# A change to a kernel

A Trainium2 kernel in raw Bass. Each change is traced through the code before it is run; then its result is given, and at the end why.

## The inputs

From the reference program:

~~~python
kernel_name = 'mk_xattn_ffn_d1_seqx_r4_7472c3'
~~~

The reference program's inputs, by name, type and shape:

~~~text
x: float32 [64, 128, 512]
ctx_2048: float32 [64, 128, 512]
L0_xattn_Wq: float32 [512, 2048]
L0_xattn_Wk: float32 [512, 512]
L0_xattn_Wv: float32 [512, 512]
L0_xattn_Wo: float32 [2048, 512]
L0_xattn_q_norm_w: float32 [128]
L0_xattn_k_norm_w: float32 [128]
L0_ffn_gate_w: float32 [12, 512]
L0_ffn_w1: float32 [12, 64, 512]
L0_ffn_w2: float32 [12, 512, 64]
L0_ffn_w3: float32 [12, 64, 512]
~~~

## The kernel

This version passes the check below. Parts that the changes do not touch are left out, as marked.

~~~python
from contextlib import ExitStack
import numpy as np
import concourse.bass as bass
from concourse import mybir
from concourse.alu_op_type import AluOpType as ALU
NB, SEQ, HID = 64, 128, 512
NH, NG, HD = 16, 4, 128
HPG = NH // NG
NC = HID // 128
NU = NB * NG
T = NB * SEQ
E, F = 12, 64
CAP = -(-T * 5 // (4 * E))
NT = -(-CAP // 128)
assert CAP % NT == 0
CP = NT * 128
STRIDE = 2 * CP
LIST1 = E * STRIDE
ROWS = LIST1 + E * CP
BIG = 1 << 20
# ... lines 21 to 27 stand in the diff
    with ExitStack() as ctx:
        def sb(name, shape, dt=f32):
# ... lines 30 to 41 stand in the diff
        d_join = [sem("d_joined_even"), sem("d_joined_odd")]
        d_join0 = [sem("d_joined_0"), sem("d_joined_1")]
        d_w13 = [sem(f"d_w13_{i}") for i in range(2)]
# ... lines 45 to 60 stand in the diff
        CNT = [(NT + 1) // 2, NT // 2]
        PAIRS = E // 2
        def join(eng, e):
            n = eng.value_load(first_n[0:1, e:e + 1], min_val=0, max_val=CAP)
            eng.dma_start(table_d[bass.ds(n + e * STRIDE, CP), :],
                          table_d[LIST1 + e * CP:LIST1 + (e + 1) * CP, :]).then_inc(
                              d_join0[e] if e < 2 else d_join[e % 2], 16)
        @block.sync
        def _(sp):
# ... lines 70 to 76 stand in the diff
                sp.dma_start(from_i[i][0:FULL, :, :], entries(j, i)).then_inc(d_from[i], 16)
            def load_to(j, i):
# ... lines 79 to 90 stand in the diff
            for i in range(2):
                load_w13(0, i)
                load_w2(0, i)
            sp.wait_ge(s_n, 1)
            join(sp, 0)
            join(sp, 2)
            sp.wait_ge(s_z, 4)
            sp.wait_ge(d_join0[0], 16)
            load_from(0, 0)
            join(sp, 4)
            sp.wait_ge(d_join0[1], 16)
            load_from(0, 1)
            for e in range(6, E, 2):
                join(sp, e)
            for i in range(2):
# ... lines 106 to 112 stand in the diff
            with sp.Fori(0, PAIRS - 2) as j:
                for i in range(2):
                    ahead_3(j, i)
                    ahead_2(j, i)
            ahead_3(PAIRS - 2, 0)
            ahead_2(PAIRS - 2, 0)
            ahead_2(PAIRS - 2, 1)
        @block.gpsimd
        def _(pool):
            def gather(j, i):
                wait_apart(pool, (d_from[i], 16 * j + 16), (xg_used[i], j))
                for t in range(NT):
# ... lines 125 to 131 stand in the diff
                for t in range(NT):
                    wait_apart(pool, (yev_done[t % 2], CNT[t % 2] * e + t // 2 + 1))
                    nc.gpsimd.indirect_dma_start(
                        out=out, out_offset=bass.IndirectOffsetOnAxis(ap=to_i[i][:, t, 0:1], axis=0),
                        in_=yb[i][:, t, :], in_offset=None, compute_op=ALU.add).then_inc(d_add[i], 16)
            for tile in from_i + to_i:
                nc.gpsimd.memset(tile[:, :, 1], 0)
                nc.gpsimd.iota(tile[:, :, 0], pattern=[[1, NT]], base=T, channel_multiplier=NT).then_inc(s_z, 1)
            for i in range(2):
                nc.gpsimd.memset(xg[i][:, :, :], 0.0).then_inc(s_z, 1)
            pool.wait_ge(s_z, 6)
            for e in range(3):
                gather(e // 2, e % 2)
            for e in range(2):
                gather((e + 3) // 2, (e + 3) % 2)
                scatter_add(0, e)
            with pool.Fori(1, PAIRS - 2) as j:
                for i in range(2):
                    gather(j + 1 + i, 1 - i)
                    scatter_add(j, i)
            gather(PAIRS - 1, 1)
            for e in range(E - 4, E):
                scatter_add(e // 2, e % 2)
            for i in range(2):
                pool.wait_ge(d_add[i], 16 * NT * PAIRS)
        @block.tensor
# ... lines 158 to 165 stand in the diff
                                                 xg[i][:, t, c * 128:(c + 1) * 128], ident[:, :])
                    tr.then_inc(tr_done, 1)
            def up(j, i):
                e = 2 * j + i
                pe.wait_ge(tr_done, NT * (e + 1))
                pe.sem_inc(xg_used[i], 1)
                pe.wait_ge(d_w13[i], 16 * (j + 1))
                for k, (lo, hi) in enumerate(HALF):
                    pe.wait_ge(ev_done, NT * e + hi // 128)
                    wait(pe, g_done, 2 * e)
                    for c in range(NC):
                        mm = nc.tensor.matmul(H_B[k][:, 0:hi - lo], w13_s[i][:, c, :], xgT[:, c, lo:hi],
                                              start=(c == 0), stop=(c == NC - 1))
# ... lines 179 to 186 stand in the diff
                        for q in range(2):
# ... lines 188 to 197 stand in the diff
                    up(j + i, 1 - i)
                down(j, i)
            nc.tensor.matmul(pb[0][:, 0:2 * E], ones_b[:, :], macc[:, :], start=True, stop=True).then_inc(s_tot, 1)
            transposes(0, 0)
            up(0, 0)
            step(0, 0)
            step(0, 1)
            with pe.Fori(1, PAIRS - 1) as j:
                step(j, 0)
                step(j, 1)
            step(PAIRS - 1, 0)
            step(PAIRS - 1, 1, more=False)
        def weigh_outputs(eng, scaled, p, j, i, between=None):
            e = 2 * j + i
            wait(eng, d_to[i], 16 * j + 16)
            wait(eng, d_add[i], 16 * NT * j)
            for n, t in enumerate(range(p, NT, 2)):
                eng.wait_ge(y_done[p], CNT[p] * e + n + 1)
                scaled(yb[i][:, t, :], Y_B[t % 3][:, :], to_i[i][:, t, 1:2].bitcast(f32)).then_inc(yev_done[p], 1)
                if between and n == 1:
# ... lines 218 to 248 stand in the diff
            with act.Fori(1, PAIRS - 1) as j:
                step(j, 0)
                step(j, 1)
            step(PAIRS - 1, 0)
            step(PAIRS - 1, 1, more=False)
        @block.vector
# ... lines 255 to 261 stand in the diff
                                            ALU.mult).then_inc(g_done, 1)
            def silu(j, i):
                e = 2 * j + i
# ... lines 265 to 274 stand in the diff
                weigh_outputs(dve, lambda o, x, w: nc.vector.tensor_scalar(o, x, w, None, ALU.mult), 1, j, i)
                if more:
                    silu(j + i, 1 - i)
            dve.wait_ge(s_tot, 1)
            nc.vector.tensor_scalar(tot[:, :], pb[0][:, 0:E], float(CAP), None, ALU.min).then_inc(s_min, 1)
            dve.wait_ge(s_min, 1)
            nc.vector.tensor_copy(first_n[:, :], tot[:, :]).then_inc(s_n, 1)
            products(0, 0)
            silu(0, 0)
            step(0, 0)
            step(0, 1)
            with dve.Fori(1, PAIRS - 1) as j:
                step(j, 0)
                step(j, 1)
            step(PAIRS - 1, 0)
            step(PAIRS - 1, 1, more=False)
def build(nc, x, xT, cT, wq, wk, wv, wo, qw, kw, gateT, w13, w2T, out):
    f32, f32r, bf16, i32, u32 = (mybir.dt.float32, mybir.dt.float32r, mybir.dt.bfloat16,
                                 mybir.dt.int32, mybir.dt.uint32)
    ACT = mybir.ActivationFunctionType
    AX = mybir.AxisListType
    xn2_d = nc.dram_tensor("xn2_scratch", (T, HID), f32, kind="Internal").ap()
    table_d = nc.dram_tensor("token_table", (ROWS, 2), i32, kind="Internal").ap()
    def wait(eng, sem, n, apart=False):
        if isinstance(n, int) and n <= 0:
            return
        if apart:
            wait_apart(eng, (sem, n))
        else:
            eng.wait_ge(sem, n)
    def wait_apart(eng, *pairs):
        with ExitStack() as regs:
            values = []
            for s, n in pairs:
                if not isinstance(n, int):
                    reg = regs.enter_context(eng.register(f"wait_{s.name}_{nc.next_id()}"))
                    eng.reg_add(reg, n, 0)
                    n = reg
                values.append((s, n))
            eng.wait_ge(s_const, 1)
            for s, n in values:
                if not (isinstance(n, int) and n <= 0):
                    eng.wait_ge(s, n)
    keep = ExitStack()
    with keep:
        def sem(name):
            return keep.enter_context(nc.semaphore(name))
        def psum(name):
            return keep.enter_context(nc.psum_tensor(name, [128, 512], f32))
        ident = keep.enter_context(nc.sbuf_tensor("ident", [128, 128], f32))
        ones_b = keep.enter_context(nc.sbuf_tensor("ones_b", [128, 128], bf16))
        macc = keep.enter_context(nc.sbuf_tensor("macc", [128, 2 * E], bf16))
        pb = [psum(f"pb{i}") for i in range(8)]
        s_table, s_const = sem("s_table_scattered"), sem("s_const")
        with ExitStack() as ctx:
            def sb(name, shape, dt=f32):
                return ctx.enter_context(nc.sbuf_tensor(name, shape, dt))
            wqp = [sb(f"wq_{p}", [128, NC, NH * HD], f32r) for p in ("hi", "lo")]
            wkvp = [sb(f"wkv_{p}", [128, 2, NC, NG * HD], f32r) for p in ("hi", "lo")]
            wop = [sb(f"wo_{p}", [128, NH, HID], f32r) for p in ("hi", "lo")]
            xp = [sb(f"x_{p}", [128, NC, 128], f32r) for p in ("hi", "lo")]
            cp = [sb(f"c_{p}", [128, NC, 128], f32r) for p in ("hi", "lo")]
            qp = [sb(f"q_{p}", [128, HPG, 128], f32r) for p in ("hi", "lo")]
            k_parts = sb("k_parts", [128, NG, 2, 128], f32r)
            kp = [k_parts[:, :, p, :] for p in range(2)]
            vp = [sb(f"v_{p}", [128, NG, HD], f32r) for p in ("hi", "lo")]
            ptp = [sb(f"pt_{p}", [128, HPG, 128], f32r) for p in ("hi", "lo")]
            otp = [sb(f"ot_{p}", [128, HPG, 128], f32r) for p in ("hi", "lo")]
            work = sb("work", [128, 8, 512])
            q_nat, probs, k_nat, xn2 = (work[:, i, :] for i in range(4))
            raw, x_stat, x_res = (work[:, i, :] for i in range(4, 7))
            junk = work[:, 7, :].rearrange("p (h t) -> p h t", h=4)
            xn2T = k_nat
            tri = sb("tri", [128, 128], bf16)
            gate = sb("gate", [128, NC, E])
            iota12 = sb("iota12", [128, E])
            mean_w = sb("mean_w", [128, 128])
            sentinel = sb("sentinel", [128, NT, 2], i32)
            small = sb("small", [128, 160])
            at = [0]
# ... lines 355 to 368 left out
            dst, tokf, entry = sm(2, i32), sm(1), sm(4, i32)
# ... lines 370 to 377 left out
            df_done, e10_done, den_done, w0_done, w1_done = (sem(n) for n in (
# ... lines 379 to 412 left out
            def lot_parts(l):
                kind, n = LOTS[l]
                cols = slice(n * 128, (n + 1) * 128)
                if kind in "kv":
                    return [w[:, "kv".index(kind), :, cols] for w in wkvp]
                if kind == "q":
                    return [w[:, :, cols] for w in wqp]
# ... lines 420 to 425 left out
            def _(sp):
# ... lines 427 to 450 left out
                for l, (kind, n) in enumerate(LOTS):
# ... lines 452 to 458 left out
                    cols = slice(n * 128, (n + 1) * 128)
                    src = (wo[cols, :] if kind == "o" else wq_v[:, :, cols] if kind == "q"
                           else wkv_v["kv".index(kind)][:, :, cols])
                    sp.dma_start(stage(l), src).then_inc(d_w[l % NST], 16)
                sp.wait_ge(s_const, 1)
                sp.dma_start(table_d[LIST1:, :].rearrange("(e p t) o -> p e (t o)", p=128, t=NT),
                             sentinel[:, :, :].rearrange("p t o -> p (t o)")[:, None, :].broadcast_to(
                                 [128, E, 2 * NT])).then_inc(d_sent, 16)
                sp.dma_start(out[T:T + CP, :], x.rearrange("b t n -> (b t) n")[0:CP, :]).then_inc(d_sent, 16)
# ... lines 468 to 482 left out
                with sp.Fori(2, NB - 1) as b:
                    body(b)
                body(NB - 1, last=True)
                store_x1(NB - 1)
                store_xn2(NB - 1)
                sp.wait_ge(d_x1, 16 * NB)
                sp.wait_ge(d_xn2, 16 * NB)
                sp.wait_ge(d_sent, 32)
            @block.tensor
            def _(pe):
# ... lines 493 to 571 left out
                def attend(b, g):
# ... lines 573 to 578 left out
                    for n, (a, b_) in enumerate(PARTS):
# ... lines 580 to 582 left out
                def out_project(b, g, h):
# ... lines 584 to 589 left out
                    for n, (a, b_) in enumerate(PARTS):
# ... lines 591 to 663 left out
                with pe.Fori(2, NB - 1) as b:
                    body(b)
                body(NB - 1, last=True)
                attend(NB - 1, NG - 1)
                for h in range(HPG):
                    out_project(NB - 1, NG - 1, h)
                transpose_x(NB - 1, last=True)
                route(NB - 1)
                positions(NB - 1, last=True)
            @block.scalar
            def _(act):
                raw_v = raw.rearrange("p (c t) -> p c t", c=NC)
                def split_c(b):
                    wait(act, d_c, 16 * (b + 1))
                    wait(act, v_done, b)
                    nc.scalar.copy(cp[0][:, :, :], raw_v).then_inc(c_hi, 1)
                def split_x(b):
                    wait(act, d_x, 16 * (b + 1))
                    wait(act, q_done, 4 * b)
                    nc.scalar.copy(xp[0][:, :, :], raw_v).then_inc(x_hi, 1)
                def copy_k(b):
# ... lines 685 to 687 left out
                    nc.scalar.copy(k_nat, Q_B[:, :]).then_inc(k_cp, 1)
# ... lines 689 to 695 left out
                def split_v(b):
                    wait(act, v_done, b + 1)
                    wait(act, ot_done, 4 * b)
                    nc.scalar.copy(vp[0][:, :, :], V_B[:, :].rearrange("p (g t) -> p g t", g=NG)).then_inc(v_hi, 1)
                def copy_q(b, g):
# ... lines 701 to 704 left out
                    nc.scalar.copy(q_nat, Q_B[:, :]).then_inc(q_cp, 1)
                def split_q(b, g):
# ... lines 707 to 709 left out
                    nc.scalar.copy(qp[0][:, :, :], QT_B[:, :].rearrange("p (h t) -> p h t", h=HPG)).then_inc(q_hi, 1)
                def copy_s2(b, g):
                    u = 4 * b + g
                    wait(act, pt_done, u)
                    for k, done in enumerate((sc_half, sc_done)):
                        wait(act, done, u + 1)
                        nc.scalar.copy(probs[:, 256 * k:256 * k + 256].rearrange("p (h t) -> p h t", h=2),
# ... lines 717 to 726 left out
                def split_p(b, g):
# ... lines 728 to 730 left out
                    nc.scalar.copy(ptp[0][:, :, :], PT_B[:, :].rearrange("p (h t) -> p h t", h=HPG)).then_inc(pt_hi, 1)
                def split_o(b, g):
# ... lines 733 to 735 left out
                    nc.scalar.copy(otp[0][:, :, :], OT_B[:, :].rearrange("p (h t) -> p h t", h=HPG)).then_inc(ot_hi, 1)
# ... lines 737 to 740 left out
                def copy_xt(b, keys_after=True):
# ... lines 742 to 744 left out
                    nc.scalar.copy(xn2T, V_B[:, :]).then_inc(xt_cp, 1)
                for l, (kind, n) in enumerate(LOTS):
# ... lines 747 to 750 left out
                    nc.scalar.copy(lot_parts(l)[0], stage(l)).then_inc(w_hi, 1)
# ... lines 752 to 788 left out
                with act.Fori(2, NB - 1) as b:
                    body(b)
                body(NB - 1, last=True)
                split_o(NB - 1, NG - 1)
                copy_xt(NB - 1, keys_after=False)
                exp_diff(NB - 1)
            @block.vector
            def _(dve):
                def minus(part, whole):
                    return nc.vector.tensor_tensor(part[1], whole, part[0].bitcast(f32), ALU.subtract)
                nc.vector.memset(mean_w[:, :], 1.0 / HID).then_inc(s_mw, 1)
# ... lines 800 to 804 left out
                nc.vector.tensor_tensor(wqk, qw_s, kw_s, ALU.mult).then_inc(wqk_done, 1)
# ... lines 806 to 823 left out
                def square_k(b):
# ... lines 825 to 827 left out
                    for g in range(NG):
                        kk = k_nat[:, g * 128:(g + 1) * 128]
                        sq = nc.vector.tensor_tensor_reduce(out=junk[:, g, :], in0=kk, in1=kk, scale=1.0, scalar=0.0,
                                                            op0=ALU.mult, op1=ALU.add, accum_out=k_ssq[:, g:g + 1])
                    sq.then_inc(k_sq, 1)
                def scale_k(b):
                    wait(dve, k_r, b + 1)
                    kv = k_nat.rearrange("p (g t) -> p g t", g=NG)
                    nc.vector.tensor_tensor(kv, kv, k_rms[:, :, None].broadcast_to([128, NG, 128]),
                                            ALU.mult).then_inc(k_sc, 1)
                def split_k(b):
                    wait(dve, k_hi, b + 1)
                    nc.vector.scalar_tensor_tensor(out=kp[1], in0=view(Q_B), scalar=wqk,
                                                   in1=kp[0].bitcast(f32), op0=ALU.mult,
                                                   op1=ALU.subtract).then_inc(k_lo, 1)
# ... lines 843 to 845 left out
                def square_q(b, g):
# ... lines 847 to 851 left out
                    for h in range(HPG):
                        qq = q_nat[:, h * 128:(h + 1) * 128]
                        sq = nc.vector.tensor_tensor_reduce(out=junk[:, h, :], in0=qq, in1=qq, scale=1.0, scalar=0.0,
                                                            op0=ALU.mult, op1=ALU.add, accum_out=q_ssq[:, h:h + 1])
# ... lines 856 to 859 left out
                def maxima(b, g):
# ... lines 861 to 874 left out
                    nc.vector.scalar_tensor_tensor(out=nmax, in0=smax, scalar=-1.0, in1=q_rms,
                                                   op0=ALU.mult, op1=ALU.mult).then_inc(nm_done, 1)
                def normalise(b, g):
# ... lines 878 to 880 left out
                    nc.vector.reciprocal(rsums, psums).then_inc(rs_done, 1)
                    wait(dve, rs_done, u + 1)
                    pv = probs.rearrange("p (h t) -> p h t", h=HPG)
                    nc.vector.tensor_tensor(pv, pv, rsums[:, :, None].broadcast_to([128, HPG, 128]),
                                            ALU.mult).then_inc(p_done, 1)
# ... lines 886 to 902 left out
                def norm2(b):
# ... lines 904 to 906 left out
                    nc.vector.tensor_scalar(xn2, x_res, mv_2[:, 0:1], rstd_2, ALU.subtract,
                                            ALU.mult).then_inc(xn2_done, 1)
# ... lines 909 to 911 left out
                def choose(b):
# ... lines 913 to 919 left out
                    nc.vector.tensor_tensor(diff, top8[:, 1:2], top8[:, 0:1], ALU.subtract).then_inc(df_done, 1)
# ... lines 921 to 926 left out
                def count(b):
                    wait(dve, pos_done, b + 1)
                    wait(dve, p2, b)
                    nc.vector.tensor_tensor(posm, OT_B[:, 0:2 * E], mask, ALU.mult).then_inc(pm, 1)
                    wait(dve, mac, b + 1)
                    nc.vector.tensor_tensor(macc[:, :], macc[:, :], mask, ALU.add).then_inc(mac, 1)
                def place(b):
                    wait(dve, e10_done, b + 1)
                    nc.vector.tensor_scalar(den, e10, 1.0, None, ALU.add).then_inc(den_done, 1)
                    wait(dve, pm, b + 1)
                    nc.vector.tensor_reduce(pos2, posm.rearrange("p (k e) -> p k e", k=2), AX.X,
                                            ALU.add).then_inc(p2, 1)
                    wait(dve, den_done, b + 1)
                    wait(dve, s_table, 32 * b)
                    nc.vector.reciprocal(entry_t[:, 0, 1:2].bitcast(f32), den).then_inc(w0_done, 1)
                    wait(dve, p2, b + 1)
                    nc.vector.tensor_scalar(over, pos2, float(CAP), float(BIG), ALU.is_ge, ALU.mult).then_inc(ov, 1)
                    wait(dve, w0_done, b + 1)
                    nc.vector.tensor_tensor(entry_t[:, 1, 1:2].bitcast(f32), entry_t[:, 0, 1:2].bitcast(f32), e10,
                                            ALU.mult).then_inc(w1_done, 1)
                    wait(dve, ov, b + 1)
                    nc.vector.tensor_tensor(over, over, pos2, ALU.add).then_inc(ovb, 1)
                    wait(dve, tok_n, b)
                    nc.vector.tensor_copy(entry_t[:, :, 0], tokf.broadcast_to([128, 2])).then_inc(tok_i, 1)
                    wait(dve, ovb, b + 1)
                    nc.vector.scalar_tensor_tensor(out=over[:, 0:1], in0=idxf[:, 0:1], scalar=float(STRIDE),
                                                   in1=over[:, 0:1], op0=ALU.mult, op1=ALU.add)
                    nc.vector.scalar_tensor_tensor(out=over[:, 1:2], in0=idxf[:, 1:2], scalar=float(CP),
                                                   in1=over[:, 1:2], op0=ALU.mult, op1=ALU.add).then_inc(d0, 1)
                    wait(dve, tok_i, b + 1)
                    nc.vector.tensor_scalar(tokf, tokf, 128.0, None, ALU.add).then_inc(tok_n, 1)
                    wait(dve, d0, b + 1)
                    nc.vector.tensor_tensor(dst, over, list_off, ALU.add).then_inc(dst_rdy, 1)
                for l in range(NLOT):
                    if l + 1 < NLOT and LOTS[l + 1][0] == "q":
                        n, part = LOTS[l + 1][1], stage(l + 1)
                        dve.wait_ge(w_mean, n + 1)
                        nc.vector.tensor_tensor(part, part, mean_cols(n)[:, None, :].broadcast_to([128, NC, 128]),
                                                ALU.subtract).then_inc(w_cent, 1)
                    dve.wait_ge(w_hi, l + 1)
                    hi, lo = lot_parts(l)
                    nc.vector.tensor_tensor(lo, stage(l), hi.bitcast(f32), ALU.subtract).then_inc(w_lo, 1)
                    if l == V_IN - 1:
                        split_c(0)
                    if l == Q_IN + 2 * NG - 1:
                        split_x(0)
                        stats_x(0)
                dve.wait_ge(s_const, 1)
                dve.wait_ge(w_lo, NLOT)
                square_k(0)
                square_q(0, 0)
                scale_k(0)
                split_k(0)
                split_q(0, 0)
                def body(b, first=False, last=False):
                    early = isinstance(b, int) and b < 2
                    for g in range(NG):
                        prev = (b, g - 1) if g else (b - 1, NG - 1)
                        nxt = (b, g + 1) if g < NG - 1 else (b + 1, 0)
                        if g == 3 and not first:
                            copy_logits(b - 1)
                        maxima(b, g)
                        if not (first and g == 0):
                            split_o(*prev)
                        if g == 1 and not first:
                            residual(b - 1)
                        if g == 2 and not first:
                            norm2(b - 1)
                        if g == 3 and not early:
                            place(b - 2)
                        if g == 3 and not first:
                            choose(b - 1)
                        normalise(b, g)
                        if g == 3 and not last:
                            split_x(b + 1)
                            square_k(b + 1)
                            stats_x(b + 1)
                            scale_k(b + 1)
                        if not (last and g == NG - 1):
                            square_q(*nxt)
                        if g == 0:
                            split_v(b)
                        if g == 3 and not last:
                            split_k(b + 1)
                        if not (last and g == NG - 1):
                            split_q(*nxt)
                        split_p(b, g)
                        if g == 0 and not last:
                            split_c(b + 1)
                        if g == 1 and not first:
                            stats_2(b - 1)
                        if g == 3 and not first:
                            count(b - 1)
                body(0, first=True)
                body(1)
# ... lines 1022 to 1033 stand in the diff
            @block.gpsimd
            def _(pool):
                nc.gpsimd.memset(ident[:, :], 0.0)
                nc.gpsimd.memset(ones_b[:, :], 1.0)
                nc.gpsimd.memset(tri[:, :], 1.0)
                nc.gpsimd.iota(iota12[:, :], pattern=[[1, E]], base=0, channel_multiplier=0,
                               allow_small_or_imprecise_dtypes=True)
                nc.gpsimd.iota(tokf, pattern=[[0, 1]], base=0, channel_multiplier=1,
                               allow_small_or_imprecise_dtypes=True)
                nc.gpsimd.memset(sentinel[:, :, 1], 0)
                nc.gpsimd.iota(sentinel[:, :, 0], pattern=[[1, NT]], base=T,
                               channel_multiplier=NT).then_inc(s_zero, 1)
                pool.wait_ge(s_zero, 1)
                nc.gpsimd.affine_select(out=ident[:, :], in_=ident[:, :], compare_op=ALU.not_equal, fill=1.0,
                                        base=0, pattern=[[-1, 128]], channel_multiplier=1)
                nc.gpsimd.affine_select(out=tri[:, :], in_=tri[:, :], compare_op=ALU.is_gt, fill=0.0,
                                        base=0, pattern=[[1, 128]], channel_multiplier=-1).then_inc(s_const, 1)
                def eps_of_x(b):
                    wait(pool, mvx_done, b + 1, apart=True)
                    nc.gpsimd.tensor_scalar(eps_x, mv_x[:, 1:2], HD * ATTN_EPS, HD * ATTN_EPS * LN_EPS,
                                            ALU.mult, ALU.add).then_inc(eps_done, 1)
                def rms_k(b):
                    wait(pool, k_sq, b + 1, apart=True)
                    nc.gpsimd.tensor_scalar(k_ms, k_ssq, 1.0 / HD, ATTN_EPS, ALU.mult, ALU.add).then_inc(k_m, 1)
                    wait(pool, k_m, b + 1)
                    wait(pool, k_sc, b)
                    nc.gpsimd.tensor_tensor(k_rms, k_ms, neghalf, ALU.pow).then_inc(k_r, 1)
                def rms_q(b, g):
                    u = 4 * b + g
                    wait(pool, q_sq, u + 1)
                    if g == 0:
                        wait(pool, eps_done, b + 1)
                    nc.gpsimd.tensor_tensor(q_ms, q_ssq, eps_x.broadcast_to([128, HPG]), ALU.add).then_inc(q_m, 1)
                    wait(pool, q_m, u + 1)
                    wait(pool, exp_done, u)
                    nc.gpsimd.tensor_tensor(q_rms, q_ms, neghalf, ALU.pow).then_inc(q_r, 1)
                def rstd2(b):
                    wait(pool, mv2_done, b + 1, apart=True)
                    nc.gpsimd.tensor_scalar(ve_2, mv_2[:, 1:2], LN_EPS, None, ALU.add).then_inc(ve2_done, 1)
                    wait(pool, ve2_done, b + 1)
                    wait(pool, xn2_done, b)
                    nc.gpsimd.tensor_tensor(rstd_2, ve_2, neghalf[:, 0:1], ALU.pow).then_inc(r2_done, 1)
                def scatter(b):
                    wait_apart(pool, (dst_rdy, b + 1), (w1_done, b + 1))
                    for k in range(2):
                        nc.gpsimd.indirect_dma_start(
                            out=table_d, out_offset=bass.IndirectOffsetOnAxis(ap=dst[:, k:k + 1], axis=0),
                            in_=entry_t[:, k, :], in_offset=None, bounds_check=ROWS - 1,
                            oob_is_err=False).then_inc(s_table, 16)
                pool.wait_ge(mac, 1)
                eps_of_x(0)
                rms_k(0)
                rms_q(0, 0)
                def body(b, first=False, last=False):
                    early = isinstance(b, int) and b < 2
                    for g in range(NG):
                        nxt = (b, g + 1) if g < NG - 1 else (b + 1, 0)
                        if g == 3 and not last:
                            rms_k(b + 1)
                            eps_of_x(b + 1)
                        if not (last and g == NG - 1):
                            rms_q(*nxt)
                        if g == 1 and not first:
                            rstd2(b - 1)
                        if g == 3 and not early:
                            scatter(b - 2)
                body(0, first=True)
                body(1)
                pool.wait_ge(d_sent, 32)
# ... lines 1103 to 1110 stand in the diff
                            macc=macc, xn2_d=xn2_d, table_d=table_d), w13=w13, w2T=w2T, out=out)
    return nc
def kernel(x, ctx_2048, L0_xattn_Wq, L0_xattn_Wk, L0_xattn_Wv, L0_xattn_Wo, L0_xattn_q_norm_w,
           L0_xattn_k_norm_w, L0_ffn_gate_w, L0_ffn_w1, L0_ffn_w2, L0_ffn_w3):
    import concourse.bacc as bacc
    from concourse.bass_utils import run_bass_kernel_spmd
    def by_width(a):
        a = np.asarray(a)
        return np.ascontiguousarray(a.reshape(NB, SEQ, NC, 128).transpose(0, 3, 2, 1))
    def pieces(a):
        return np.ascontiguousarray(a.reshape(NC, 128, -1).transpose(1, 0, 2))
    w1, w2, w3 = (np.asarray(a) for a in (L0_ffn_w1, L0_ffn_w2, L0_ffn_w3))
    w13 = np.concatenate([w1, w3], axis=1).transpose(0, 2, 1)
    w13 = np.ascontiguousarray(w13.reshape(E, NC, 128, 2 * F).transpose(0, 2, 1, 3))
    arrays = {
        "x": np.ascontiguousarray(x), "xT": by_width(x), "cT": by_width(ctx_2048),
        "wq": np.ascontiguousarray(L0_xattn_Wq), "wk": np.ascontiguousarray(L0_xattn_Wk),
        "wv": np.ascontiguousarray(L0_xattn_Wv), "wo": np.ascontiguousarray(L0_xattn_Wo),
        "qw": np.asarray(L0_xattn_q_norm_w).reshape(HD, 1), "kw": np.asarray(L0_xattn_k_norm_w).reshape(HD, 1),
        "gateT": pieces(np.asarray(L0_ffn_gate_w).T), "w13": w13,
        "w2T": np.ascontiguousarray(w2.transpose(0, 2, 1)),
    }
    nc = bacc.Bacc("TRN2", target_bir_lowering=False, num_devices=1)
    aps = {n: nc.dram_tensor(n, a.shape, mybir.dt.from_np(a.dtype), kind="ExternalInput").ap()
           for n, a in arrays.items()}
    out = nc.dram_tensor("out", (T + CP, HID), mybir.dt.float32, kind="ExternalOutput").ap()
    build(nc, out=out, **aps)
    result = run_bass_kernel_spmd(nc, [arrays], core_ids=[0])
    return result.results[0]["out"][:T].reshape(NB, SEQ, HID)
~~~

## The check

Each version is built for the chip and then run in the instruction-level simulator with its race detector on. The run must end, and the outputs must be finite and agree with the reference within bounds. A version can fail by a data race, a semaphore race, a deadlock, NaN or inf, wrong values, a read of memory that it has not written, or a refusal by the build. The simulator fills memory that was never written with NaN and refuses most reads of bytes that still belong to an earlier tile.

## Change 1, to the kernel above

~~~diff
--- before.py
+++ after.py
@@ -21,7 +21,7 @@
 ATTN_EPS, LN_EPS = 1e-6, 1e-5
 LOWEST = float(np.finfo(np.float32).min)
 def experts(nc, gt, w13, w2T, out):
-    f32, i32 = mybir.dt.float32, mybir.dt.int32
+    f32, f32r, i32 = mybir.dt.float32, mybir.dt.float32r, mybir.dt.int32
     ACT = mybir.ActivationFunctionType
     wait, wait_apart, sem, pb, ident, ones_b, macc, xn2_d, table_d = (gt[k] for k in (
         "wait", "wait_apart", "sem", "pb", "ident", "ones_b", "macc", "xn2_d", "table_d"))
@@ -30,12 +30,13 @@
             return ctx.enter_context(nc.sbuf_tensor(name, shape, dt))
         tot, first_n = sb("tot", [128, E]), sb("first_n", [128, E], i32)
         w13_s = [sb(f"w13_{i}", [128, NC, 2 * F]) for i in range(2)]
-        w2_s = [sb(f"w2_{i}", [F, HID]) for i in range(2)]
+        w2_s = [sb(f"w2_{i}", [2 * F, HID]) for i in range(2)]
+        w2_hi, w2_lo, h_parts = sb("w2_hi", [2 * F, HID], f32r), sb("w2_lo", [F, HID], f32r), sb("h_parts", [2 * F, CP], f32r)
         from_i = [sb(f"from_{i}", [128, NT, 2], i32) for i in range(2)]
         to_i = [sb(f"to_{i}", [128, NT, 2], i32) for i in range(2)]
         xg = [sb(f"xg_{i}", [128, NT, HID]) for i in range(2)]
         xgT = sb("xgT", [128, NC, CP])
-        h3, g13, eg, hT = (sb(nm, [F, CP]) for nm in ("h3", "g13", "eg", "hT"))
+        h3, g13, eg = (sb(nm, [F, CP]) for nm in ("h3", "g13", "eg"))
         yb = [sb(f"yb_{i}", [128, NT, HID]) for i in range(2)]
         T_B, H_B, Y_B = pb[0:3], pb[3:5], pb[5:8]
         s_tot, s_min, s_n = sem("totals_done"), sem("totals_clipped"), sem("first_n_done")
@@ -45,16 +46,16 @@
         d_w2 = [sem(f"d_w2_{i}") for i in range(2)]
         d_from = [sem(f"d_from{i}") for i in range(2)]
         d_to = [sem(f"d_to{i}") for i in range(2)]
-        d_g = [sem(f"d_gathered{i}") for i in range(2)]
+        d_g = [[sem(f"d_gathered{i}_{t}") for t in range(NT)] for i in range(2)]
         d_add = [sem(f"d_added{i}") for i in range(2)]
-        w2_used = [sem(f"w2_used{i}") for i in range(2)]
+        w2_hi_done, w2_lo_done, down_done = sem("w2_hi_done"), sem("w2_lo_done"), sem("down_done")
         xg_used = [sem(f"xg_used{i}") for i in range(2)]
         s_z = sem("xg_zeroed")
         tr_done, ev_done = sem("xg_transposed"), sem("xgT_copied")
         y_done = [sem("y_even"), sem("y_odd")]
         yev_done = [sem("yb_even"), sem("yb_odd")]
-        h_done, h3_done, g_done, e_done, dn_done, rc_done, hs_done = (sem(nm) for nm in (
-            "h_done", "h3_copied", "g13_done", "exp_g_done", "den_done", "recip_done", "h_silu_done"))
+        h_done, h3_done, g_done, e_done, dn_done, rc_done, hs_done, hh_done, hl_done = (sem(nm) for nm in (
+            "h_done", "h3_copied", "g13_done", "exp_g_done", "den_done", "recip_done", "h_silu_done", "h_hi", "h_lo"))
         block = ctx.enter_context(nc.Block())
         FULL = CAP // NT
         HALF = [(0, 512), (512, CP)]
@@ -70,7 +71,8 @@
             def load_w13(j, i):
                 sp.dma_start(w13_s[i][:, :, :], w13[2 * j + i]).then_inc(d_w13[i], 16)
             def load_w2(j, i):
-                sp.dma_start(w2_s[i][:, :], w2T[2 * j + i]).then_inc(d_w2[i], 16)
+                for half in (slice(0, F), slice(F, 2 * F)):
+                    sp.dma_start(w2_s[i][half, :], w2T[2 * j + i]).then_inc(d_w2[i], 16)
             def entries(j, i):
                 return table_d[bass.ds((2 * j + i) * STRIDE, CAP), :].rearrange("(p t) o -> p t o", t=NT)
             def load_from(j, i):
@@ -79,12 +81,12 @@
                 sp.dma_start(to_i[i][0:FULL, :, :], entries(j, i)).then_inc(d_to[i], 16)
             def ahead_3(j, i):
                 n = (j + 1 + i, 1 - i)
-                wait_apart(sp, (d_g[1 - i], 16 * NT * (j + i + 1)))
+                wait_apart(sp, (xg_used[1 - i], j + i + 1))
                 load_from(*n)
                 wait_apart(sp, (h_done, 2 * (2 * j + i + 2)))
                 load_w13(*n)
             def ahead_2(j, i):
-                wait_apart(sp, (w2_used[i], j + 1))
+                wait_apart(sp, (w2_lo_done, 2 * j + i + 1))
                 load_w2(j + 1, i)
                 wait_apart(sp, (d_add[i], 16 * NT * (j + 1)))
                 load_to(j + 1, i)
@@ -106,7 +108,7 @@
                 load_to(0, i)
             for p in range(2):
                 sp.wait_ge(d_join[p], 16 * (E // 2 - 1))
-            sp.wait_ge(d_g[0], 16 * NT)
+            sp.wait_ge(xg_used[0], 1)
             load_from(1, 0)
             sp.wait_ge(h_done, 2)
             load_w13(1, 0)
@@ -125,7 +127,7 @@
                     nc.gpsimd.indirect_dma_start(
                         out=xg[i][:, t, :], out_offset=None, in_=xn2_d,
                         in_offset=bass.IndirectOffsetOnAxis(ap=from_i[i][:, t, 0:1], axis=0),
-                        bounds_check=T - 1, oob_is_err=False).then_inc(d_g[i], 16)
+                        bounds_check=T - 1, oob_is_err=False).then_inc(d_g[i][t], 16)
             def scatter_add(j, i):
                 e = 2 * j + i
                 wait_apart(pool, (d_to[i], 16 * j + 16), (d_add[1 - i], 16 * NT * (j + i)))
@@ -158,8 +160,8 @@
         def _(pe):
             def transposes(j, i):
                 e = 2 * j + i
-                pe.wait_ge(d_g[i], 16 * NT * (j + 1))
                 for t in range(NT):
+                    pe.wait_ge(d_g[i][t], 16 * (j + 1))
                     wait(pe, ev_done, NT * e + max(0, t - 2))
                     for c in range(NC):
                         tr = nc.tensor.transpose(T_B[t % 3][:, c * 128:(c + 1) * 128],
@@ -179,8 +181,7 @@
                     mm.then_inc(h_done, 1)
             def down(j, i):
                 e = 2 * j + i
-                pe.wait_ge(d_w2[i], 16 * (j + 1))
-                pe.wait_ge(hs_done, e + 1)
+                pe.wait_ge(w2_lo_done, e + 1)
                 for t in range(NT):
                     p = t % 2
                     if t < 3:
@@ -188,10 +189,13 @@
                             wait(pe, yev_done[q], CNT[q] * e)
                     else:
                         pe.wait_ge(yev_done[1 - p], CNT[1 - p] * e + (t - 3) // 2 + 1)
-                    nc.tensor.matmul(Y_B[t % 3][:, :], hT[:, t * 128:(t + 1) * 128], w2_s[i][:, :],
-                                     start=True, stop=True).then_inc(y_done[p], 1)
+                    cols = slice(t * 128, (t + 1) * 128)
+                    pe.wait_ge(hl_done, 2 * e + (1 if cols.stop <= 512 else 2))
+                    nc.tensor.matmul(Y_B[t % 3][:, :], h_parts[:, cols], w2_hi[:, :], start=True, stop=False)
+                    nc.tensor.matmul(Y_B[t % 3][:, :], h_parts[0:F, cols], w2_lo[:, :],
+                                     start=False, stop=True).then_inc(y_done[p], 1)
                 pe.wait_ge(y_done[(NT - 1) % 2], CNT[(NT - 1) % 2] * (e + 1))
-                pe.sem_inc(w2_used[i], 1)
+                pe.sem_inc(down_done, 1)
             def step(j, i, more=True):
                 if more:
                     transposes(j + i, 1 - i)
@@ -218,31 +222,44 @@
                     between()
         @block.scalar
         def _(act):
-            def first_half(j, i):
+            def split_h(e, k):
+                lo, hi = HALF[k]
+                act.wait_ge(hs_done, 2 * e + k + 1)
+                wait(act, down_done, e)
+                nc.scalar.copy(h_parts[0:F, lo:hi], g13[:, lo:hi]).then_inc(hh_done, 1)
+            def first_half(j, i, more=True):
                 e = 2 * j + i
                 wait(act, h_done, 2 * e)
                 for t in range(NT):
                     act.wait_ge(tr_done, NT * e + t + 1)
                     nc.scalar.copy(xgT[:, :, t * 128:(t + 1) * 128],
                                    T_B[t % 3][:, :].rearrange("p (c t) -> p c t", c=NC)).then_inc(ev_done, 1)
+                act.wait_ge(d_w2[i], 32 * (j + 1))
+                wait(act, down_done, e)
+                nc.scalar.copy(w2_hi[:, :], w2_s[i][:, :]).then_inc(w2_hi_done, 1)
                 wait(act, g_done, 2 * e)
                 for k, (lo, hi) in enumerate(HALF):
+                    if more:
+                        split_h(e - 1, k)
                     act.wait_ge(h_done, 2 * e + k + 1)
                     nc.scalar.copy(h3[:, lo:hi], H_B[k][F:2 * F, 0:hi - lo]).then_inc(h3_done, 1)
             def exp_g(j, i):
                 e = 2 * j + i
                 act.wait_ge(g_done, 2 * e + 2)
-                wait(act, hs_done, e)
+                wait(act, hs_done, 2 * e)
                 nc.scalar.activation(eg[:, :], g13[:, :], ACT.Exp, scale=-1.0).then_inc(e_done, 1)
             def step(j, i, more=True):
                 if more:
                     first_half(j + i, 1 - i)
+                else:
+                    for k in range(2):
+                        split_h(2 * j + i, k)
                 weigh_outputs(act, lambda o, x, w: nc.scalar.activation(o, x, ACT.Copy, scale=w), 0, j, i,
                               between=(lambda: exp_g(j + i, 1 - i)) if more else None)
             act.wait_ge(s_n, 1)
             for e in range(1, E, 2):
                 join(act, e)
-            first_half(0, 0)
+            first_half(0, 0, more=False)
             exp_g(0, 0)
             step(0, 0)
             step(0, 1)
@@ -255,7 +272,7 @@
         def _(dve):
             def products(j, i):
                 e = 2 * j + i
-                wait(dve, hs_done, e)
+                wait(dve, hl_done, 2 * e)
                 for k, (lo, hi) in enumerate(HALF):
                     dve.wait_ge(h3_done, 2 * e + k + 1)
                     nc.vector.tensor_tensor(g13[:, lo:hi], H_B[k][0:F, 0:hi - lo], h3[:, lo:hi],
@@ -265,10 +282,18 @@
                 dve.wait_ge(e_done, e + 1)
                 nc.vector.tensor_scalar(eg[:, :], eg[:, :], 1.0, None, ALU.add).then_inc(dn_done, 1)
                 dve.wait_ge(dn_done, e + 1)
-                nc.vector.reciprocal(eg[:, :], eg[:, :]).then_inc(rc_done, 1)
-                dve.wait_ge(rc_done, e + 1)
-                wait(dve, w2_used[(1 - i)], j + i)
-                nc.vector.tensor_tensor(hT[:, :], g13[:, :], eg[:, :], ALU.mult).then_inc(hs_done, 1)
+                for k, (lo, hi) in enumerate(HALF):
+                    nc.vector.reciprocal(eg[:, lo:hi], eg[:, lo:hi]).then_inc(rc_done, 1)
+                    dve.wait_ge(rc_done, 2 * e + k + 1)
+                    nc.vector.tensor_tensor(g13[:, lo:hi], g13[:, lo:hi], eg[:, lo:hi], ALU.mult).then_inc(hs_done, 1)
+                    if k == 0:
+                        dve.wait_ge(w2_hi_done, e + 1)
+                        nc.vector.tensor_tensor(w2_lo[:, :], w2_s[i][0:F, :], w2_hi[0:F, :].bitcast(f32),
+                                                ALU.subtract).then_inc(w2_lo_done, 1)
+                for k, (lo, hi) in enumerate(HALF):
+                    dve.wait_ge(hh_done, 2 * e + k + 1)
+                    nc.vector.tensor_tensor(h_parts[F:2 * F, lo:hi], g13[:, lo:hi], h_parts[0:F, lo:hi].bitcast(f32),
+                                            ALU.subtract).then_inc(hl_done, 1)
             def step(j, i, more=True):
                 if more:
                     products(j + i, 1 - i)
@@ -1022,12 +1047,12 @@
                 with dve.Fori(2, NB - 1) as b:
                     body(b)
                 body(NB - 1, last=True)
+                place(NB - 2)
                 split_o(NB - 1, NG - 1)
                 residual(NB - 1)
                 stats_2(NB - 1)
                 norm2(NB - 1)
                 copy_logits(NB - 1)
-                place(NB - 2)
                 choose(NB - 1)
                 count(NB - 1)
                 place(NB - 1)
@@ -1103,8 +1128,8 @@
                 with pool.Fori(2, NB - 1) as b:
                     body(b)
                 body(NB - 1, last=True)
+                scatter(NB - 2)
                 rstd2(NB - 1)
-                scatter(NB - 2)
                 scatter(NB - 1)
                 pool.wait_ge(s_table, 32 * NB)
         experts(nc, gt=dict(wait=wait, wait_apart=wait_apart, sem=sem, pb=pb, ident=ident, ones_b=ones_b,
~~~

### Trace

1. Hunks in order.
 - Names: `f32r` is added to `experts`.
 - Buffers: `w2_s` becomes [128, 512]. `w2_hi` [128, 512], `w2_lo` [64, 512] and `h_parts` [128, 896], all f32r, appear; `hT` goes.
 - Semaphores: `d_g` becomes 2 x 7. `w2_used` is replaced by `w2_hi_done`, `w2_lo_done`, `down_done`; `hh_done`, `hl_done` are new.
 - SP: `load_w2` issues two DMAs per expert. `load_from` waits on `xg_used`, and `load_w2` on `w2_lo_done`.
 - Pool: each gather increments `d_g[i][t]`.
 - PE: `transposes` waits per tile. `down` runs two matmuls per tile on `Y_B` and increments `down_done`.
 - ACT: `split_h` is new; `first_half` gains the `w2_hi` copy and calls `split_h(e - 1, k)`.
 - DVE: `products` waits on `hl_done`; `silu` works by halves and makes `w2_lo` and the low part of h.
 - Tail of the attention phase: `place(NB - 2)` and `scatter(NB - 2)` move earlier.

2. Constants. T = 8192, CAP = 854, NT = 7, FULL = 122, CP = 896. HALF is (0, 512) and (512, 896). CNT = [4, 3], PAIRS = 6.

3. Space in `experts`: the change adds 2048 + 2048 + 3584 bytes and removes 3584, so 4 KiB per partition. The large tiles are `xg` 28672, `yb` 28672, `xgT` 14336, three of 3584, the weights 12288 and `h_parts` 3584. The sum is near 98 KB, far below about 208 KiB.

4. Is the arithmetic right? `h_parts` rows 0 to 63 hold the high part and rows 64 to 127 the low part. `w2_hi` holds the same weights in both halves, because `load_w2` fills both. The first matmul gives (hi + lo) times w_hi, the second adds hi times w_lo. `start=True, stop=False` then `start=False, stop=True` is one group in one bank, 512 fp32 columns. The values would be right, and both operands of each matmul are f32r.

5. Are the new DVE operands legal? `h_parts[F:2 * F]` is an output starting at partition 64; its inputs `g13` and `h_parts[0:F]` both start at partition 0. For `w2_lo`, `w2_s[i][0:F]` and `w2_hi[0:F]` also start together. The Trainium skill's page on VectorE warns about two SBUF inputs in different quadrants; neither instruction is such a pair.

6. Does `d_w2` count correctly? Two DMAs give 32 per use and ACT waits `32 * (j + 1)`, so only the full count passes. The reload waits `w2_lo_done` at 2j + i + 1. DVE increments that after its own read of `w2_s` and after `w2_hi_done`, which covers ACT's read. Ordered.

7. Does `load_from` on `xg_used` protect `from_i`? `up` increments `xg_used[i]` after `pe.wait_ge(tr_done, NT * (e + 1))`, and those transposes waited for every `d_g[i][t]`. All seven gathers that read `from_i[i]` have therefore landed. The next gather into `xg[i]` waits `(xg_used[i], j)`, so each `d_g[i][t]` has one DMA outstanding. These lines hold.

8. First trip on ACT, expert 0. `first_half(0, 0, more=False)`: e = 0. Seven copies of xgT, `d_w2[0]` at 32, `wait(act, down_done, 0)` returns at once, `w2_hi` is copied and `w2_hi_done` = 1. The h3 copies bring `h3_done` to 2. `exp_g(0, 0)` waits `g_done` >= 2 and sets `e_done` = 1. Nothing has called `split_h` yet.

9. Expert 0 on DVE. `products(0, 0)` skips its wait and sets `g_done` = 2. `silu(0, 0)` sets `dn_done` = 1, `rc_done` = 1, `hs_done` = 1. It finds `w2_hi_done` >= 1 and sets `w2_lo_done` = 1, then the second half gives `rc_done` = 2 and `hs_done` = 2. It next stands at `dve.wait_ge(hh_done, 2 * e + k + 1)`, value 1. Who raises `hh_done`? Only `split_h`, on ACT.

10. Second trip on ACT, `step(0, 0)` calls `first_half(0, 1)`, e = 1, `more` at its default True. `wait(act, h_done, 2)` passes after `up(0, 0)`. The seven xgT copies pass on `tr_done` 8 to 14. `d_w2[1]` reaches 32. Then comes `wait(act, down_done, e)` with e = 1, before the copy into `w2_hi`. The only calls of `split_h(e - 1, k)` in this function stand below it, in the loop over HALF.

11. Can `down_done` reach 1 while ACT stands there? It is raised only by `pe.sem_inc(down_done, 1)` at the end of `down`. `down(0, 0)` has `pe.wait_ge(w2_lo_done, 1)`, met in step 9. For t = 0, cols.stop = 128, so it needs `hl_done` >= 1. `hl_done` is raised only by DVE after `hh_done` >= 1. `hh_done` is raised only by `split_h(0, 0)`, which ACT has not issued.

12. The cycle, then: ACT waits for `down_done` 1, PE for `hl_done` 1, DVE for `hh_done` 1, and the instruction giving `hh_done` 1 sits behind ACT's wait on ACT's own in-order stream. Is the wait optional? `wait` drops only an int n <= 0; here n = 1, so `eng.wait_ge` is emitted. No timing breaks the cycle.

13. Does PE have another path to `down(0, 0)`? `step(0, 0)` does the transposes and `up` of expert 1 first. `up(0, 1)` needs `g_done` >= 2, met, and `ev_done` 11 and 14, met by ACT's copies before its stall. `h_done` reaches 4, and PE arrives at `down(0, 0)` and stops at the first tile. No ordering in `step` and `up` on PE can supply `hh_done`. Pool stops at `yev_done` in `scatter_add(0, 0)`. SP is left waiting for a later `w2_lo_done` or `d_add`.

14. Is there a race before that point? `h_parts[0:F]` and `w2_hi` are written once at most, each after its producer's semaphore. `g13` is rewritten by DVE in halves after `exp_g` read it, covered by `e_done`. In-place reciprocal and multiply are separated by `rc_done`, now 2e + k + 1, matching two increments per expert. No unordered pair is seen.

15. Tail of attention. `place(NB - 2)` needs `e10_done` and `pos_done` of NB - 2, whose DVE sources `choose` and `count` ran in `body(NB - 1)` at g = 3. ACT's printed tail holds only `exp_diff(NB - 1)`, so that of NB - 2 belongs to its body, partly left out. `scatter(NB - 2)` waits `dst_rdy` and `w1_done` from that `place`, now ahead of `norm2(NB - 1)`, which needs `rstd2(NB - 1)`. DVE issues `place` first, so Pool going first on `scatter` forms no cycle.

16. Weighing. The arithmetic, the weight reload, the gather semaphores and the moved tail all hold. The `down_done` wait in `first_half` stands ahead of the `split_h` calls on which `down` of the previous expert depends, and it stops the kernel at expert 1 on every schedule. The forecast is that the run never ends: a deadlock among ACT, PE and DVE.

Verdict before the run: it deadlocks (chance of passing: 3 in 100).

### Result

The version deadlocked.

~~~text
DeadlockException: Deadlock detected!
simulate(): machine quiescent with 20 timeline(s) still parked — deadlock:
  Core 0: ACT waits for PE, PE waits for DVE, DVE waits for ACT.
  The program has branches, so an instruction said to be still to come may never run.
  Core 0: ACT is stuck at I-4898 (TensorCopy, kernel.py:239): down_done (Sem228) is 0 and must be >= 1. PE I-4268 (EventSemaphore, just before kernel.p
~~~

## Trying a fix

Steps 10 to 12 found it: `TensorCopy` I-4898 at line 239 is the `w2_hi` copy, with `down_done` 0 where expert 1 needs 1. Both `split_h` and ACT's first two weighings must precede that wait; the end of `exp_g` supplies both.

~~~diff
--- before.py
+++ after.py
@@ -235,7 +235,4 @@
                     nc.scalar.copy(xgT[:, :, t * 128:(t + 1) * 128],
                                    T_B[t % 3][:, :].rearrange("p (c t) -> p c t", c=NC)).then_inc(ev_done, 1)
-                act.wait_ge(d_w2[i], 32 * (j + 1))
-                wait(act, down_done, e)
-                nc.scalar.copy(w2_hi[:, :], w2_s[i][:, :]).then_inc(w2_hi_done, 1)
                 wait(act, g_done, 2 * e)
                 for k, (lo, hi) in enumerate(HALF):
@@ -249,4 +246,7 @@
                 wait(act, hs_done, 2 * e)
                 nc.scalar.activation(eg[:, :], g13[:, :], ACT.Exp, scale=-1.0).then_inc(e_done, 1)
+                act.wait_ge(d_w2[i], 32 * (j + 1))
+                wait(act, down_done, e)
+                nc.scalar.copy(w2_hi[:, :], w2_s[i][:, :]).then_inc(w2_hi_done, 1)
             def step(j, i, more=True):
                 if more:
~~~

When `between` runs, ACT has split the previous h and weighed tiles 0 and 2. DVE weighs tiles 1 and 3 before `silu`, so all seven tiles of `down` can finish and `down_done` can reach e. Counts and space stay the same, and `w2_hi_done` still comes before its reader. The remaining risk is a second fault in the tail or in left-out lines; a pass is likely. Chance of passing: 88 in 100.

The patched version passed the check.

The run confirms that the patch cures the deadlock on the simulator; it was not run on a chip. The weights, counts and two-part product of the change all stay. Against the kernel before the change, an overlap on ACT is given up: its weighing of tiles 4 and 6 comes behind `wait(act, down_done, e)`, so it cannot start before all seven tiles of that `down` are finished. In change 1 all four of ACT's weighings stood behind that wait.

## Why change 1 failed

The deciding rule comes from the code and the Trainium skill's PSUM page: ScalarE's queue is strict FIFO, so a later copy cannot overtake a waiting one. Moving the `w2_hi` copy only below the `split_h` calls would still leave it ahead of the weighings that `down` waits for through `yev_done`.

The same semaphore cycle would hang a chip; not run there. The kernel before the change had neither `down_done` nor `split_h`: PE read `w2_s` directly.

The trace in hindsight. The forecast was right, by the reported cause; steps 10 to 12 decided it. The recounted numbers agree: `tr_done` 8 to 14, `ev_done` 11 and 14, 98304 bytes in step 3. One detail is off, without effect on the verdict: step 15 says `place(NB - 2)` needs `pos_done`, but `place` waits for `pm`, which `count` raises; `pos_done` is the wait of `count` itself. Step 15 rested partly on left-out lines for `exp_diff(NB - 2)`. The patched version leaves the moved tail, the `d_w2` count of 32 and the per-tile `d_g` alone and passes. That is a result for them together, in the simulator only.

To carry over. When a one-buffer operand gains a "previous use finished" wait on an in-order engine, check whether that previous use needs an instruction the same engine issues only after the wait. Trace it at the second trip, since the first drops the wait.
